# A change to a kernel

A Trainium2 kernel in Tile. Each change is traced through the code before it is run; then its result is given, and at the end why.

## The inputs

The reference program's inputs, by name, type and shape:

~~~text
x: float32 [16, 128, 256]
ctx_512: float32 [16, 128, 128]
itok_BxS2xS_0_7: int32 [16, 128, 128]
L0_attn_W_Q: float32 [16, 256, 64]
L0_attn_b_Q: float32 [16, 64]
L0_attn_W_K: float32 [16, 256, 64]
L0_attn_b_K: float32 [16, 64]
L0_attn_W_V: float32 [16, 256, 64]
L0_attn_b_V: float32 [16, 64]
L0_attn_W_O: float32 [16, 64, 256]
L0_attn_b_O: float32 [256]
L0_xattn_proj_in: float32 [8, 512, 256]
L0_xattn_proj_out: float32 [8, 256, 512]
L0_ffn_router_w: float32 [256, 16]
L0_ffn_wg_r: float32 [16, 256, 64]
L0_ffn_wu_r: float32 [16, 256, 64]
L0_ffn_wd_r: float32 [16, 64, 256]
L0_ffn_wg_s: float32 [2, 256, 128]
L0_ffn_wu_s: float32 [2, 256, 128]
L0_ffn_wd_s: float32 [2, 128, 256]
L1_attn_Wqkv: float32 [256, 768]
L1_attn_Wproj: float32 [256, 256]
L1_attn_bproj: float32 [256]
L1_xattn_Wq: float32 [256, 256]
L1_xattn_bq: float32 [256]
L1_xattn_Wk: float32 [128, 256]
L1_xattn_bk: float32 [256]
L1_xattn_Wv: float32 [128, 256]
L1_xattn_bv: float32 [256]
L1_xattn_Wo: float32 [256, 256]
L1_xattn_bo: float32 [256]
L1_ffn_gate_w: float32 [8, 256]
L1_ffn_gate_b: float32 [8]
L1_ffn_rms_w: float32 [8]
L1_ffn_w1: float32 [8, 256, 512]
L1_ffn_b1: float32 [8, 512]
L1_ffn_w2: float32 [8, 512, 256]
L1_ffn_b2: float32 [8, 256]
~~~

## The kernel

This version passes the check below. Parts that the changes do not touch are left out, as marked.

~~~python
from contextlib import ExitStack
import concourse.bass as bass
import concourse.tile as tile
from concourse import mybir
from concourse.masks import make_identity
from concourse._compat import with_exitstack
F32 = mybir.dt.float32
I32 = mybir.dt.int32
AF = mybir.ActivationFunctionType
ALU = mybir.AluOpType
AX = mybir.AxisListType
P = 128
D = 256
KC = D // P
NB = 16
GB = 4
# ... lines 17 to 38 stand in the diff
            out=x, in_=a["x"][g * GB:(g + 1) * GB].rearrange("b p d -> p b d")
        )
        return x
    def load_w(pool, name, *parts):
        w = pool.tile([P, 2048], F32, tag=pool.name, name=name)
        views, at = [], 0
        for part in parts:
            p_, r, c = part.shape
            v = w[:, at:at + r * c].rearrange("p (r c) -> p r c", r=r)
# ... lines 48 to 69 stand in the diff
    nc.gpsimd.memset(ones, 1.0)
    mhalf = cp.tile([P, GB], F32, tag="mhalf", name="mhalf")
    nc.gpsimd.memset(mhalf, -0.5)
    def keep_where(t, pattern, base, mult, fill):
        nc.gpsimd.affine_select(
            out=t, in_=t, pattern=pattern, compare_op=ALU.is_ge,
            fill=fill, base=base, channel_multiplier=mult,
        )
    def mask(name, fill, width):
        t = cp.tile([P, P], F32, tag=name, name=name)
        nc.gpsimd.memset(t, 3.0e38)
        if width is None:
            keep_where(t, [[-1, P]], 0, 1, fill)
        else:
            keep_where(t, [[-1, P]], width, 1, fill)
            keep_where(t, [[1, P]], width, -1, fill)
# ... lines 86 to 95 stand in the diff
    nc.gpsimd.memset(hm, 1.0)
    keep_where(hm, [[-16, 8]], 0, 1, 0.0)
    keep_where(hm, [[16, 8]], 15, -1, 0.0)
    nc.vector.tensor_tensor(hm4, hm[:, 0:4], hm[:, 4:8], ALU.add)
    nc.vector.tensor_reduce(even, hm.rearrange("p (r k) -> p k r", k=2), AX.X, ALU.add)
    order = cp.tile([P, GB, 16], F32, tag="order", name="order")
    nc.gpsimd.iota(
# ... lines 103 to 122 stand in the diff
    bp1 = spread("L1_attn_bproj")
    bq1 = const("bq1", [P, KC], a["L1_xattn_bq"])
    bk1 = const("bk1", [P, KC], a["L1_xattn_bk"])
    bv1 = spread("L1_xattn_bv")
    bo1 = spread("L1_xattn_bo")
    gw = const("gw", [P, KC, 8], a["L1_ffn_gate_w"])
    gb = spread("L1_ffn_gate_b")
# ... lines 130 to 148 stand in the diff
                nc.scalar.copy(xT[:, c, :], pt)
        return xT
    class Norm:
        def __init__(self, x):
            self.x = x
            self.mv = sp.tile([P, GB, 2], F32, tag="mv", name="mv")
        def bias(self, row):
# ... lines 156 to 162 stand in the diff
            else:
# ... lines 164 to 172 stand in the diff
            rstd = sp.tile([P, GB], F32, tag="rstd", name="rstd")
            nc.gpsimd.tensor_tensor(rstd, ve, mhalf, ALU.pow)
            for b in range(GB):
                nc.vector.tensor_scalar(
                    self.x[:, b, :], self.x[:, b, :],
                    self.mv[:, b, 0:1], rstd[:, b:b + 1], ALU.subtract, ALU.mult,
# ... lines 179 to 395 stand in the diff
        for c in range(KC):
            pq = bank("H")
            project(pq, w, slice(c * P, (c + 1) * P), xT)
            if bias is None:
                nc.vector.tensor_scalar(qT[:, c, :], pq, 0.25, None, ALU.mult)
            else:
                nc.vector.tensor_scalar(
                    qT[:, c, :], pq, bias[:, c:c + 1], 0.25, ALU.add, ALU.mult
                )
# ... lines 405 to 476 stand in the diff
        it = p2.tile([P, GB, P], I32, tag="it", name="it", bufs=1)
        nc.sync.dma_start(
            out=it, in_=a["itok_BxS2xS_0_7"][g * GB:(g + 1) * GB].rearrange("b k s -> k b s")
        )
# ... lines 481 to 503 stand in the diff
                nc.sync.dma_start(
                    out=held[4 * q + r:4 * q + r + 1, :], in_=sums[32 * r:32 * r + 1, :]
                )
            yield 1.0
        gates_of[g] = held
    def ensemble0(x, xT, g):
        gates = {}
        w_exp0 = {}
        def hidden(i):
            e, c = divmod(i, 4)
            if c == 0:
                w_exp0[e] = load_expert0(e)
                gates[e] = p2.tile([P, T], F32, tag="sg", name="gt")
                nc.sync.dma_start(
                    out=gates[e], in_=gates_of[g][e:e + 1, :].to_broadcast([P, T])
                )
            ph = bank("H")
            project(ph, w_exp0[e][0], slice(c * P, (c + 1) * P), xT)
            hT = p3.tile([P, T], F32, tag="hT", name="hT")
            nc.vector.scalar_tensor_tensor(
# ... lines 524 to 530 stand in the diff
        norm.done()
    def small(tag, n=16):
        return p2.tile([P, GB, n], F32, tag=tag, name=tag)
    def narrow(tag):
        return p2.tile([P, GB], F32, tag=tag, name=tag)
    def wide(t, n):
        return t.unsqueeze(2).to_broadcast([P, GB, n])
    def route(xT):
# ... lines 539 to 545 stand in the diff
        nm = narrow("r_nm")
        nc.vector.tensor_reduce(nm, pl, AX.X, ALU.max, negate=True)
        pr = small("r_p")
        nc.vector.tensor_tensor(pr, pl, wide(nm, 16), ALU.add)
        nc.scalar.activation(pr, pr, AF.Exp)
        tot = narrow("r_t")
        nc.vector.tensor_reduce(tot, pr, AX.X, ALU.add)
        nc.vector.reciprocal(tot, tot)
        nc.vector.tensor_tensor(pr, pr, wide(tot, 16), ALU.mult)
        def best(p, k):
            m = narrow(f"r_m{k}")
            nc.vector.tensor_reduce(m, p, AX.X, ALU.max)
            at = small(f"r_at{k}")
            nc.vector.tensor_tensor(at, p, wide(m, 16), ALU.is_equal)
            nc.vector.tensor_tensor(at, at, order, ALU.mult)
            first = narrow(f"r_f{k}")
            nc.vector.tensor_reduce(first, at, AX.X, ALU.min)
            one = small(f"r_o{k}")
            nc.vector.tensor_tensor(one, at, wide(first, 16), ALU.is_equal)
            return m, one
        m1, o1 = best(pr, 1)
        rest = small("r_rest")
        nc.vector.scalar_tensor_tensor(
            out=rest, in0=o1, scalar=-2.0, in1=pr, op0=ALU.mult, op1=ALU.add
        )
        m2, o2 = best(rest, 2)
        den = narrow("r_den")
        nc.vector.tensor_tensor(den, m1, m2, ALU.add)
        nc.vector.tensor_scalar(den, den, 1e-9, None, ALU.add)
        nc.vector.reciprocal(den, den)
        for m, o in ((m1, o1), (m2, o2)):
            nc.vector.tensor_tensor(m, m, den, ALU.mult)
# ... lines 578 to 587 stand in the diff
        nc.sync.dma_start(out=held, in_=comb)
# ... lines 589 to 613 stand in the diff
                    )
# ... lines 615 to 623 stand in the diff
        norm.done()
    def gate1(xT):
# ... lines 626 to 632 stand in the diff
        yield 0.9
        lo = small("g_l", 8)
        nc.vector.tensor_tensor(lo, pl, gb.unsqueeze(1).to_broadcast([P, GB, 8]), ALU.add)
        sq = small("g_s", 8)
        nc.vector.tensor_tensor(sq, lo, lo, ALU.mult)
        ms = narrow("g_ms")
        nc.vector.tensor_reduce(ms, sq, AX.X, ALU.add)
        nc.vector.tensor_scalar(ms, ms, 0.125, EPS_RMS, ALU.mult, ALU.add)
        rs = narrow("g_rs")
        nc.gpsimd.tensor_tensor(rs, ms, mhalf, ALU.pow)
        nc.vector.tensor_tensor(lo, lo, wide(rs, 8), ALU.mult)
        nc.vector.tensor_tensor(
            lo, lo, rms.unsqueeze(1).to_broadcast([P, GB, 8]), ALU.mult
        )
        nm = narrow("g_nm")
        nc.vector.tensor_reduce(nm, lo, AX.X, ALU.max, negate=True)
        nc.vector.tensor_tensor(lo, lo, wide(nm, 8), ALU.add)
        nc.scalar.activation(lo, lo, AF.Exp, scale=2.0)
        g = p2.tile([P, GB], F32, tag="g_g", name="g_g", bufs=4)
        nc.vector.tensor_reduce(g, lo, AX.X, ALU.add)
        nc.vector.reciprocal(g, g)
        den = narrow("g_d")
        nc.vector.tensor_scalar(den, g, 1e-6, None, ALU.add)
        nc.vector.reciprocal(den, den)
        nc.vector.tensor_tensor(g, g, den, ALU.mult)
        return g
    def experts1(x, xT, ng):
        w_exp1 = {}
        def hidden(i):
            e, c = divmod(i, 4)
            if c == 0:
                w_exp1[e] = load_expert1(e)
            ph = bank("H")
            project(ph, w_exp1[e][0], slice(c * P, (c + 1) * P), xT)
            hT = p3.tile([P, T], F32, tag="hT", name="hT")
            nc.scalar.activation(hT, ph, AF.Gelu, bias=b1[:, i:i + 1])
            return hT
        norm = Norm(x)
        for b in range(GB):
            nc.vector.scalar_tensor_tensor(
# ... lines 673 to 704 stand in the diff
        elif number == 3:
            yield from attention1(x, xT)
        elif number == 4:
            yield from cross1(x, xT, g)
        else:
            yield from experts1(x, xT, extra[g])
            nc.sync.dma_start(
# ... lines 712 to 761 stand in the diff
    def chunks(w):
        *lead, k, n = w.shape
        w = w.reshape(*lead, k // P, P, n)
        return np.swapaxes(w, -3, -2)
    def heads(w):
        return np.transpose(w, (1, 0, 2)).reshape(w.shape[1], -1)
    o = {k: v[k] for k in ("x", "ctx_512", "itok_BxS2xS_0_7")}
    for k in ("W_Q", "W_K", "W_V"):
        o[f"L0_attn_{k}"] = chunks(heads(v[f"L0_attn_{k}"]))
    o["L0_attn_W_O"] = chunks(v["L0_attn_W_O"].reshape(-1, D))
    for k in ("b_Q", "b_K"):
        o[f"L0_attn_{k}"] = v[f"L0_attn_{k}"].reshape(8, P).T
    o["L0_attn_b_V"] = v["L0_attn_b_V"].reshape(1, -1)
    o["L0_attn_b_O"] = v["L0_attn_b_O"].reshape(1, -1)
# ... lines 776 to 778 left out
    for k in ("wg_r", "wu_r", "wg_s", "wu_s"):
        o[f"L0_ffn_{k}"] = chunks(heads(v[f"L0_ffn_{k}"]))
    for k in ("wd_r", "wd_s"):
        o[f"L0_ffn_{k}"] = chunks(v[f"L0_ffn_{k}"].reshape(-1, D))
    o["L1_attn_Wqkv"] = chunks(v["L1_attn_Wqkv"])
    o["L1_attn_Wproj"] = chunks(v["L1_attn_Wproj"])
# ... lines 785 to 787 left out
    o["L1_xattn_Wo"] = chunks(v["L1_xattn_Wo"])
# ... lines 789 to 800 left out
def kernel(**inputs):
# ... lines 802 to 804 left out
    arrays, args = {}, {}
    for name, t in _layouts(inputs).items():
        arrays[f"in_{name}"] = t
        args[name] = nc.dram_tensor(
# ... lines 809 to 815 left out
~~~

## The check

Each version is built for the chip and then run in the instruction-level simulator with its race detector on. The run must end, and the outputs must be finite and agree with the reference within bounds. A version can fail by a data race, a semaphore race, a deadlock, NaN or inf, wrong values, a read of memory that it has not written, or a refusal by the build. The simulator fills memory that was never written with NaN and refuses most reads of bytes that still belong to an earlier tile. Tile gives a tile its slot at its first write; tiles of one tag take their slots in the order in which the code first writes them, while other ready work may be reordered; a deadlock over slots is found when the kernel is built.

## Change 1, to the kernel above

~~~diff
--- before.py
+++ after.py
@@ -17,22 +17,28 @@
 NG = NB // GB
 T = GB * P
 NH = 16
-LAG = 2
 EPS = 1e-5
 EPS_RMS = 2.0 ** -23
 @with_exitstack
 def kernel_body(ctx: ExitStack, tc: tile.TileContext, a: dict, out: bass.AP):
     nc = tc.nc
     cp = ctx.enter_context(tc.tile_pool(name="const", bufs=1))
-    wp = ctx.enter_context(tc.tile_pool(name="weights", bufs=3))
+    wp = ctx.enter_context(tc.tile_pool(name="dense", bufs=3))
+    ap = ctx.enter_context(tc.tile_pool(name="attn", bufs=3))
     xp = ctx.enter_context(tc.tile_pool(name="acts", bufs=NG))
     p2 = ctx.enter_context(tc.tile_pool(name="p2", bufs=2))
     p3 = ctx.enter_context(tc.tile_pool(name="p3", bufs=3))
-    dp = ctx.enter_context(tc.tile_pool(name="dram", bufs=2, space=bass.MemoryType.DRAM))
+    p4 = ctx.enter_context(tc.tile_pool(name="p4", bufs=4))
+    dp = ctx.enter_context(tc.tile_pool(name="dram", bufs=NG, space=bass.MemoryType.DRAM))
     sp = ctx.enter_context(tc.tile_pool(name="small", bufs=4))
     ps = ctx.enter_context(tc.tile_pool(name="psum", bufs=2, space=bass.MemoryType.PSUM))
     def bank(tag):
         return ps.tile([P, T], F32, tag=tag, name=f"ps{tag}")
+    def mm(*args, **kw):
+        return tc.keep_in_program_order(nc.tensor.matmul(*args, **kw))
+    def transpose(out_, in_):
+        n = in_.shape[0]
+        return tc.keep_in_program_order(nc.tensor.transpose(out_, in_, ident[:n, :n]))
     def load_x(g):
         x = xp.tile([P, GB, D], F32, tag="x", name="x")
         nc.sync.dma_start(
@@ -48,22 +54,28 @@
             nc.sync.dma_start(out=v, in_=part)
             views.append(v)
             at += r * c
-        return views if len(views) > 1 else views[0]
-    first = ExitStack()
-    f1 = first.enter_context(tc.tile_pool(name="first1", bufs=4))
-    f3 = first.enter_context(tc.tile_pool(name="first3", bufs=1))
-    fz = first.enter_context(tc.tile_pool(name="firstz", bufs=4))
-    f2 = first.enter_context(tc.tile_pool(name="first2", bufs=2))
-    xs = [load_x(0)]
-    wq0 = load_w(f1, "wq0", a["L0_attn_W_Q"])
-    wk0 = load_w(f1, "wk0", a["L0_attn_W_K"])
-    wv0 = load_w(f1, "wv0", a["L0_attn_W_V"])
-    xs += [load_x(g) for g in range(1, NG)]
-    wo0 = load_w(f1, "wo0", a["L0_attn_W_O"])
+        return views
+    def load_quad(j):
+        cols = slice(j * D, (j + 1) * D)
+        return load_w(
+            ap, f"wquad{j}", a["L0_attn_W_Q"][:, :, cols], a["L0_attn_W_K"][:, :, cols],
+            a["L0_attn_W_V"][:, :, cols], a["L0_attn_W_O"][:, 2 * j:2 * j + 2, :],
+        )
     def load_expert0(e):
         return load_w(wp, f"we0_{e}", a["L0_xattn_proj_in"][e], a["L0_xattn_proj_out"][e])
     def load_expert1(e):
         return load_w(wp, f"we1_{e}", a["L1_ffn_w1"][e], a["L1_ffn_w2"][e])
+    def load_experts(t):
+        if t == 0:
+            return load_w(wp, "ws", a["L0_ffn_wg_s"], a["L0_ffn_wu_s"], a["L0_ffn_wd_s"])
+        cols = slice((t - 1) * D, t * D)
+        return load_w(
+            wp, f"wr{t}", a["L0_ffn_wg_r"][:, :, cols], a["L0_ffn_wu_r"][:, :, cols],
+            a["L0_ffn_wd_r"][:, 2 * t - 2:2 * t, :],
+        )
+    xs = [load_x(0)]
+    first_quad = load_quad(0)
+    xs += [load_x(g) for g in range(1, NG)]
     ident = cp.tile([P, P], F32, tag="ident", name="ident")
     make_identity(nc, ident)
     ones = cp.tile([P, P], F32, tag="ones", name="ones")
@@ -86,10 +98,6 @@
         return t
     causal = mask("causal", -100000.0, None)
     band = mask("band", -1000000000.0, 8)
-    half = cp.tile([P, 2], F32, tag="half", name="half")
-    nc.gpsimd.memset(half, 1.0)
-    keep_where(half, [[-64, 2]], 0, 1, 0.0)
-    keep_where(half, [[64, 2]], 63, -1, 0.0)
     hm = cp.tile([P, 8], F32, tag="hm", name="hm")
     hm4 = cp.tile([P, 4], F32, tag="hm4", name="hm4")
     even = cp.tile([P, 2], F32, tag="even", name="even")
@@ -103,20 +111,17 @@
         order, pattern=[[0, GB], [1, 16]], base=-16, channel_multiplier=0,
         allow_small_or_imprecise_dtypes=True,
     )
-    def const(name, shape, src, pool=None):
-        t = (pool or cp).tile(shape, F32, tag=name, name=name)
+    def const(name, shape, src):
+        t = cp.tile(shape, F32, tag=name, name=name)
         nc.gpsimd.dma_start(out=t, in_=src)
         return t
-    def spread(name, pool=None):
+    def spread(name):
         n = a[name].shape[1]
-        return const("b_" + name, [P, n], a[name].to_broadcast([P, n]), pool)
+        return const("b_" + name, [P, n], a[name].to_broadcast([P, n]))
     bq0 = const("bq0", [P, 8], a["L0_attn_b_Q"])
     bk0 = const("bk0", [P, 8], a["L0_attn_b_K"])
-    bk0h = cp.tile([P, 2, 8], F32, tag="bk0h", name="bk0h")
-    for h in range(2):
-        nc.vector.tensor_scalar(bk0h[:, h, :], bk0, half[:, h:h + 1], None, ALU.mult)
-    bv0 = spread("L0_attn_b_V", f3)
-    bo0 = spread("L0_attn_b_O", f3)
+    bv0 = spread("L0_attn_b_V")
+    bo0 = spread("L0_attn_b_O")
     ctxs = cp.tile([P, NB, P], F32, tag="ctx", name="ctx")
     nc.gpsimd.dma_start(out=ctxs, in_=a["ctx_512"].rearrange("b k s -> k b s"))
     rw = const("rw", [P, KC, 16], a["L0_ffn_router_w"])
@@ -130,19 +135,53 @@
     rms = spread("L1_ffn_rms_w")
     b1 = const("b1", [P, 32], a["L1_ffn_b1"])
     b2 = const("b2", [8, D], a["L1_ffn_b2"])
-    b2sum = cp.tile([P, D], F32, tag="b2sum", name="b2sum")
-    pb = bank("H")[:, :D]
-    nc.tensor.matmul(pb, lhsT=ones[0:8, :], rhs=b2, start=True, stop=True)
-    nc.vector.tensor_copy(b2sum, pb)
+    UNTIL = "until"
+    class Stream:
+        def __init__(self, gen):
+            self.gen, self.at, self.can, self.share, self.over = gen, 0.0, None, 0.0, False
+    class Weaver:
+        def __init__(self):
+            self.now = 0.0
+            self.short = []
+        def piece(self, t):
+            t.can = None
+            try:
+                got = next(t.gen)
+            except StopIteration:
+                t.over = True
+                return 0.0
+            if callable(got):
+                t.can = got
+            elif isinstance(got, tuple):
+                t.at = got[1]
+            else:
+                self.now += got
+                return got
+            return 0.0
+        def weave(self, main, side=None, us=(1.0, 1.0)):
+            main.share = 0.0
+            if side is not None:
+                side.share = 0.0
+            while not main.over:
+                mains = [t for t in (main, side) if t is not None and not t.over]
+                free = [t for t in self.short + mains if t.can is None or t.can()]
+                assert free, "nothing can go on"
+                ready = [t for t in free if t.at <= self.now]
+                if ready:
+                    t = min(ready, key=lambda t: (t in mains, t.share))
+                else:
+                    t = min(free, key=lambda t: t.at)
+                t.share += self.piece(t) / us[t is side]
+                if t.over and t in self.short:
+                    self.short.remove(t)
+    weaver = Weaver()
     def transposed(x, xT=None):
         if xT is None:
             xT = xp.tile([P, KC, T], F32, tag="xT", name="xT")
         for c in range(KC):
             pt = bank("H")
             for b in range(GB):
-                nc.tensor.transpose(
-                    pt[:, b * P:(b + 1) * P], x[:, b, c * P:(c + 1) * P], ident
-                )
+                transpose(pt[:, b * P:(b + 1) * P], x[:, b, c * P:(c + 1) * P])
             if c == 0:
                 nc.vector.tensor_copy(xT[:, c, :], pt)
             else:
@@ -156,7 +195,7 @@
             nc.gpsimd.tensor_tensor(
                 self.x, self.x, row.unsqueeze(1).to_broadcast([P, GB, D]), ALU.add
             )
-        def add(self, b, y, scale=None):
+        def add(self, b, y, scale=None, last=True):
             r = self.x[:, b, :]
             if scale is None:
                 nc.vector.tensor_tensor(r, y, r, ALU.add)
@@ -164,9 +203,10 @@
                 nc.vector.scalar_tensor_tensor(
                     out=r, in0=y, scalar=scale, in1=r, op0=ALU.mult, op1=ALU.add
                 )
-            st = sp.tile([P, 6], F32, tag="st", name="st")
-            nc.vector.bn_stats(st, r)
-            nc.vector.bn_aggr(self.mv[:, b, :], st)
+            if last:
+                st = sp.tile([P, 6], F32, tag="st", name="st")
+                nc.vector.bn_stats(st, r)
+                nc.vector.bn_aggr(self.mv[:, b, :], st)
         def done(self):
             ve = sp.tile([P, GB], F32, tag="ve", name="ve")
             nc.vector.tensor_scalar(ve, self.mv[:, :, 1], EPS, None, ALU.add)
@@ -179,217 +219,215 @@
                 )
     def project(pt, w, cols, xT):
         for c in range(KC):
-            nc.tensor.matmul(
-                pt, lhsT=w[:, c, cols], rhs=xT[:, c, :], start=c == 0, stop=c == KC - 1
-            )
-    def softmax(s, mask):
-        if mask is not None:
-            sm = p3.tile([P, 4, P], F32, tag="s", name="sm")
-            nc.vector.tensor_tensor(sm, s, mask.unsqueeze(1).to_broadcast([P, 4, P]), ALU.min)
-            s = sm
-        nmax = sp.tile([P, 4], F32, tag="nmax", name="nmax")
-        nc.vector.tensor_reduce(nmax, s, AX.X, ALU.max, negate=True)
-        e = p3.tile([P, 4, P], F32, tag="p", name="e", bufs=4)
-        total = sp.tile([P, 4], F32, tag="total", name="total")
-        for h in range(4):
+            mm(pt, lhsT=w[:, c, cols], rhs=xT[:, c, :], start=c == 0, stop=c == KC - 1)
+    def values(xT, w, k, evict):
+        v = p3.tile([P, GB, D], F32, tag="v", name="v")
+        for b in range(0, GB, 2):
+            pv = bank("H").rearrange("p (b f) -> p b f", b=2)
+            for i in range(2):
+                for c in range(k):
+                    mm(
+                        pv[:, i, :], lhsT=xT[:, c, (b + i) * P:(b + i + 1) * P],
+                        rhs=w[:, c, :], start=c == 0, stop=c == k - 1,
+                    )
+            evict(v[:, b:b + 2, :], pv)
+            yield 0.86 * k
+        return v
+    def softmax(s, seen):
+        n = 2 * s.shape[2]
+        if seen is not None:
+            sm = p2.tile([P, n, P], F32, tag="s", name="sm")
+            nc.vector.tensor_tensor(
+                sm.rearrange("p (s h) k -> p s h k", s=2), s,
+                seen.unsqueeze(1).unsqueeze(1).to_broadcast([P, 2, n // 2, P]), ALU.min,
+            )
+        nmax = sp.tile([P, n], F32, tag="nmax", name="nmax")
+        if seen is not None:
+            nc.vector.tensor_reduce(nmax, sm, AX.X, ALU.max, negate=True)
+        else:
+            nc.vector.tensor_reduce(
+                nmax.rearrange("p (s h) -> p s h", s=2), s, AX.X, ALU.max, negate=True
+            )
+        e = p3.tile([P, n, P], F32, tag="p", name="e")
+        total = sp.tile([P, n], F32, tag="total", name="total")
+        for h in range(n):
             nc.scalar.activation(
-                e[:, h, :], s[:, h, :], AF.Exp, bias=nmax[:, h:h + 1],
-                accum_out=total[:, h:h + 1],
-            )
-        inv = sp.tile([P, 4], F32, tag="inv", name="inv")
+                e[:, h, :], sm[:, h, :] if seen is not None else s[:, h // (n // 2), h % (n // 2), :],
+                AF.Exp, bias=nmax[:, h:h + 1], accum_out=total[:, h:h + 1],
+            )
+        inv = sp.tile([P, n], F32, tag="inv", name="inv")
         nc.vector.reciprocal(inv, total)
-        nc.gpsimd.tensor_tensor(e, e, inv.unsqueeze(2).to_broadcast([P, 4, P]), ALU.mult)
+        nc.gpsimd.tensor_tensor(e, e, inv.unsqueeze(2).to_broadcast([P, n, P]), ALU.mult)
         return e
     def weights_T(e):
         pt = bank("O").rearrange("p (h q) -> p h q", h=4)
         for h in range(4):
-            nc.tensor.transpose(pt[:, h, :], e[:, h, :], ident)
-        eT = p3.tile([P, 4, P], F32, tag="pt", name="eT", bufs=4)
+            transpose(pt[:, h, :], e[:, h, :])
+        eT = p4.tile([P, 4, P], F32, tag="pt", name="eT")
         nc.scalar.copy(eT, pt)
         return eT
-    def together(first, *steps):
-        for step in steps:
-            tc.add_manual_dep(
-                first.ins, step.ins.name,
-                mybir.DependencyInfo(mybir.DependencyClass.Sync, mybir.DependencyReason.DATA),
-                reason="together",
-            )
-    GAP = "gap"
-    class Stream:
-        def __init__(self, gen, us):
-            self.gen, self.us, self.done, self.at, self.can = gen, us, 0.0, 0.0, None
-    class Weaver:
-        def __init__(self):
-            self.now = 0.0
-            self.short = []
-        def piece(self, t):
-            t.can = None
-            try:
-                got = next(t.gen)
-            except StopIteration:
-                return False
-            if callable(got):
-                t.can = got
-            elif isinstance(got, tuple):
-                t.at = self.now + got[1]
-            else:
-                self.now += got
-                t.done += got
-            return True
-        def weave(self, *streams):
-            live = list(streams)
-            while live:
-                free = [t for t in self.short + live if t.can is None or t.can()]
-                assert free, "nothing can go on"
-                ready = [t for t in free if t.at <= self.now]
-                if ready:
-                    t = min(ready, key=lambda t: (t in live, t.done / t.us))
-                else:
-                    t = min(free, key=lambda t: t.at)
-                if not self.piece(t):
-                    (live if t in live else self.short).remove(t)
-    def pipelined(first, second, units, lag=LAG):
-        ahead = []
-        for u in units:
-            ahead.append((u, (yield from first(u))))
-            if len(ahead) > lag:
-                u0, got = ahead.pop(0)
-                yield from second(u0, got)
-        for u0, got in ahead:
-            yield from second(u0, got)
-    def attention0(x, xT, tag):
+    def attention0(x, xT, g):
         norm = Norm(x)
         norm.bias(bo0)
-        qkv = {}
-        zT = [None] * 4
+        heads = {}
         def project_quad(j):
+            wq, wk, wv, wo = first_quad if g == 0 and j == 0 else load_quad(j)
             qT = p2.tile([P, 2, T], F32, tag="qT", name="qT")
-            kT = f2.tile([P, 2, 2, T], F32, tag="kT", name="kT")
-            v = p2.tile([P, GB, D], F32, tag="v", name="v")
+            kT = p2.tile([P, 2, T], F32, tag="kT", name="kT")
             for i in range(2):
                 c = 2 * j + i
-                cols = slice(c * P, (c + 1) * P)
+                cols = slice(i * P, (i + 1) * P)
                 pq = bank("H")
-                project(pq, wq0, cols, xT)
+                project(pq, wq, cols, xT)
                 nc.vector.tensor_scalar(
                     qT[:, i, :], pq, bq0[:, c:c + 1], 0.125, ALU.add, ALU.mult
                 )
                 pk = bank("H")
-                project(pk, wk0, cols, xT)
-                for h in range(2):
-                    nc.scalar.activation(
-                        kT[:, i, h, :], pk, AF.Identity,
-                        bias=bk0h[:, h, c:c + 1], scale=half[:, h:h + 1],
+                project(pk, wk, cols, xT)
+                nc.scalar.activation(kT[:, i, :], pk, AF.Identity, bias=bk0[:, c:c + 1])
+                yield 3.44
+            def with_bias(v, pv):
+                nc.vector.tensor_tensor(
+                    v, pv, bv0[:, j * D:(j + 1) * D].unsqueeze(1).to_broadcast([P, 2, D]),
+                    ALU.add,
+                )
+            v = yield from values(xT, wv, KC, with_bias)
+            heads[j] = qT, kT, v, wo
+        def scores(j, b):
+            qT, kT, _, _ = heads[j]
+            at = slice(b * P, (b + 1) * P)
+            s = ps.tile([P, 2, T], F32, tag="S", name="psS", bufs=1)[:, :, :D].rearrange(
+                "p s (i k) -> p s i k", i=2
+            )
+            for i in range(2):
+                for k in range(2):
+                    rows = slice(64 * k, 64 * k + 64)
+                    mm(
+                        s[:, k, i, :], lhsT=qT[rows, i, at], rhs=kT[rows, i, at],
+                        start=True, stop=True,
                     )
-                yield 3.44
-            cols = slice(j * D, (j + 1) * D)
-            for b in range(0, GB, 2):
-                pv = bank("H").rearrange("p (b f) -> p b f", b=2)
+            return softmax(s, causal)
+        def output(j, b, zT):
+            po = bank("H")[:, :D]
+            for i in range(2):
+                mm(po, lhsT=zT[:, i, :], rhs=heads[j][3][:, i, :], start=i == 0, stop=i == 1)
+            norm.add(b, po, last=j == 3)
+        yield from project_quad(0)
+        units = [(j, b) for j in range(4) for b in range(GB)]
+        e, eT, zT, at = {}, {}, {}, {}
+        ahead = None
+        for n in range(len(units) + 5):
+            if n < 16:
+                j, b = units[n]
+                e[n] = scores(j, b)
+                at["e", n] = weaver.now + 9.0
+                yield 0.6
+                if b == 0 and j < 3:
+                    ahead = project_quad(j + 1)
+                if ahead is not None:
+                    got = next(ahead, None)
+                    if b == 3:
+                        rest = [t for t in ahead]
+                        got = (got or 0.0) + sum(rest)
+                        ahead = None
+                    yield got
+            m = n - 2
+            if m in e:
+                yield UNTIL, at["e", m]
+                eT[m] = weights_T(e.pop(m))
+                at["t", m] = weaver.now + 2.5
+                yield 0.5
+            m = n - 5
+            if m in zT:
+                yield UNTIL, at["z", m]
+                output(*units[m], zT.pop(m))
+                yield 0.86
+            m = n - 4 if n < 16 else n - 4
+            if m in eT:
+                j, b = units[m]
+                yield UNTIL, at["t", m]
+                pz = bank("O")[:, :D].rearrange("p (c q) -> p c q", c=2)
+                got = eT.pop(m)
                 for i in range(2):
-                    for c in range(KC):
-                        nc.tensor.matmul(
-                            pv[:, i, :], lhsT=xT[:, c, (b + i) * P:(b + i + 1) * P],
-                            rhs=wv0[:, c, cols], start=c == 0, stop=c == KC - 1,
+                    for k in range(2):
+                        h = 2 * i + k
+                        mm(
+                            pz[64 * k:64 * k + 64, i, :],
+                            lhsT=heads[j][2][:, b, 64 * h:64 * h + 64], rhs=got[:, 2 * k + i, :],
+                            start=True, stop=True,
                         )
-                nc.vector.tensor_tensor(
-                    v[:, b:b + 2, :], pv,
-                    bv0[:, cols].unsqueeze(1).to_broadcast([P, 2, D]), ALU.add,
-                )
-                yield 1.72
-            qkv[j] = qT, kT, v
-        def scores(u):
-            j, b = u
-            if b == 0:
-                yield from project_quad(j)
-            qT, kT, _ = qkv[j]
-            s = bank("S").rearrange("p (h k) -> p h k", h=4)
-            at = slice(b * P, (b + 1) * P)
-            for i in range(2):
-                nc.tensor.matmul(
-                    s[:, 2 * i:2 * i + 2, :], lhsT=qT[:, i, at], rhs=kT[:, i, :, at],
-                    start=True, stop=True,
-                )
-            got = softmax(s, causal)
-            yield 0.86
-            return got
-        def values(u, e):
-            j, b = u
-            eT = weights_T(e)
-            yield 0.5
-            pz = bank(tag)[:, :D].rearrange("p (c q) -> p c q", c=2)
-            for h in range(4):
-                nc.tensor.matmul(
-                    pz[64 * (h % 2):64 * (h % 2) + 64, h // 2, :],
-                    lhsT=qkv[j][2][:, b, 64 * h:64 * h + 64], rhs=eT[:, h, :],
-                    start=True, stop=True,
-                )
-            if b == 0:
-                zT[j] = fz.tile([P, 2, T], F32, tag="zT", name="zT")
-            nc.scalar.copy(zT[j][:, :, b * P:(b + 1) * P], pz)
-            yield 0.5
-            if j == 3:
-                po = bank("H")[:, :D]
-                for c in range(8):
-                    nc.tensor.matmul(
-                        po, lhsT=zT[c // 2][:, c % 2, b * P:(b + 1) * P], rhs=wo0[:, c, :],
-                        start=c == 0, stop=c == 7,
-                    )
-                norm.add(b, po)
-                yield 3.5
-        yield from pipelined(scores, values, [(j, b) for j in range(4) for b in range(GB)])
+                zT[m] = p3.tile([P, 2, P], F32, tag="z", name="zT")
+                nc.scalar.copy(zT[m], pz)
+                at["z", m] = weaver.now + 2.5
+                yield 0.6
+        assert not e and not eT and not zT
         norm.done()
-    def attention16(x, qT, kT, v, wo, bo, mask):
+    def attention16(x, qT, kT, v, wo, bo, seen):
         norm = Norm(x)
         norm.bias(bo)
-        zs = {}
-        def scores(u):
-            b, c = u
+        def scores(b, c):
             at = slice(b * P, (b + 1) * P)
-            kb = later["kb"].tile([P, 4, P], F32, tag="kb", name="kb")
+            kb = p2.tile([P, 4, P], F32, tag="kb", name="kb")
             nc.gpsimd.tensor_tensor(
                 kb, kT[:, c, at].unsqueeze(1).to_broadcast([P, 4, P]),
                 hm4.unsqueeze(2).to_broadcast([P, 4, P]), ALU.mult,
             )
-            got = [bank("S") for _ in range(2)]
-            for k, s in enumerate(got):
+            yield UNTIL, weaver.now + 2.0
+            s = ps.tile([P, 2, T], F32, tag="S", name="psS", bufs=1)
+            for k in range(2):
                 rows = slice(64 * k, 64 * k + 64)
-                nc.tensor.matmul(
-                    s, lhsT=qT[rows, c, at], rhs=kb[rows].rearrange("p h k -> p (h k)"),
+                mm(
+                    s[:, k, :], lhsT=qT[rows, c, at], rhs=kb[rows].rearrange("p h k -> p (h k)"),
                     start=True, stop=True,
                 )
-            got = [softmax(s.rearrange("p (h k) -> p h k", h=4), mask) for s in got]
-            yield 0.9
-            return got
-        def values(u, got):
-            b, c = u
-            eT = [weights_T(e) for e in got]
-            yield 1.0
+            return softmax(s.rearrange("p s (h k) -> p s h k", h=4), seen)
+        def weigh(b, c, eT):
             pz = bank("O")[:, :D].rearrange("p (k q) -> p k q", k=2)
             for r in range(4):
                 rows = slice(32 * r, 32 * r + 32)
-                nc.tensor.matmul(
+                mm(
                     pz[rows], lhsT=v[:, b, c * P + 32 * r:c * P + 32 * r + 32],
                     rhs=eT[r // 2][:, 2 * (r % 2):2 * (r % 2) + 2, :],
                     start=True, stop=True,
                 )
             if c == 0:
-                zs[b] = p2.tile([P, 2, P], F32, tag="z", name="zT16")
+                zT[b] = p3.tile([P, 2, P], F32, tag="z", name="zT16")
             half_z = p2.tile([P, P], F32, tag="hz", name="hz")
             nc.scalar.activation(half_z, pz[:, 0, :], AF.Copy, scale=even[:, 0:1])
             nc.vector.scalar_tensor_tensor(
-                out=zs[b][:, c, :], in0=pz[:, 1, :], scalar=even[:, 1:2], in1=half_z,
+                out=zT[b][:, c, :], in0=pz[:, 1, :], scalar=even[:, 1:2], in1=half_z,
                 op0=ALU.mult, op1=ALU.add,
             )
-            yield 0.5
-            if c == 1:
-                po = bank("H")[:, :D]
-                for k in range(KC):
-                    nc.tensor.matmul(
-                        po, lhsT=zs[b][:, k, :], rhs=wo[:, k, :], start=k == 0, stop=k == KC - 1
-                    )
-                norm.add(b, po)
-                yield 0.9
-        yield from pipelined(scores, values, [(b, c) for b in range(GB) for c in range(2)], 1)
+        def output(b):
+            po = bank("H")[:, :D]
+            for k in range(KC):
+                mm(po, lhsT=zT[b][:, k, :], rhs=wo[:, k, :], start=k == 0, stop=k == KC - 1)
+            norm.add(b, po)
+        units = [(b, c) for b in range(GB) for c in range(2)]
+        e, eT, zT, at = {}, {}, {}, {}
+        for n in range(len(units) + 4):
+            if n < 8:
+                e[n] = yield from scores(*units[n])
+                at["e", n] = weaver.now + 14.0
+                yield 1.06
+            m = n - 1
+            if m in e:
+                yield UNTIL, at["e", m]
+                got = e.pop(m)
+                eT[m] = [weights_T(got[:, 4 * k:4 * k + 4, :]) for k in range(2)]
+                at["t", m] = weaver.now + 3.5
+                yield 1.0
+            m = n - 3
+            if ("z", m) in at and units[m][1] == 1:
+                yield UNTIL, at["z", m]
+                output(units[m][0])
+                yield 0.86
+            m = n - 2
+            if m in eT:
+                yield UNTIL, at["t", m]
+                weigh(*units[m], eT.pop(m))
+                at["z", m] = weaver.now + 3.0
+                yield 0.63
         norm.done()
     def queries16(xT, w, bias):
         qT = p2.tile([P, KC, T], F32, tag="qT", name="qT")
@@ -405,72 +443,54 @@
             yield 1.72
         return qT
     def attention1(x, xT):
-        wqkv, wo = w_attn1
+        wqkv, wo = load_w(ap, "wa1", a["L1_attn_Wqkv"], a["L1_attn_Wproj"])
         qT = yield from queries16(xT, wqkv, None)
-        kT = later["p2"].tile([P, KC, T], F32, tag="kT16", name="kT")
+        kT = p2.tile([P, KC, T], F32, tag="kT", name="kT")
         for c in range(KC):
             pk = bank("H")
             project(pk, wqkv, slice(D + c * P, D + (c + 1) * P), xT)
             nc.scalar.copy(kT[:, c, :], pk)
             yield 1.72
-        v = p2.tile([P, GB, D], F32, tag="v", name="v")
-        for b in range(0, GB, 2):
-            pv = bank("H").rearrange("p (b f) -> p b f", b=2)
-            for i in range(2):
-                for c in range(KC):
-                    nc.tensor.matmul(
-                        pv[:, i, :], lhsT=xT[:, c, (b + i) * P:(b + i + 1) * P],
-                        rhs=wqkv[:, c, 2 * D:3 * D], start=c == 0, stop=c == KC - 1,
-                    )
-            nc.scalar.copy(v[:, b:b + 2, :], pv)
-            yield 1.72
+        v = yield from values(xT, wqkv[:, :, 2 * D:3 * D], KC, nc.scalar.copy)
         yield from attention16(x, qT, kT, v, wo, bp1, band)
     def cross1(x, xT, g):
-        wq, wk, wv, wo = w_cross1
-        qT = yield from queries16(xT, wq, bq1)
+        wq, wk, wv, wo = load_w(
+            ap, "wx1", a["L1_xattn_Wq"], a["L1_xattn_Wk"], a["L1_xattn_Wv"], a["L1_xattn_Wo"]
+        )
         pc = bank("H")
         for b in range(GB):
-            nc.tensor.transpose(pc[:, b * P:(b + 1) * P], ctxs[:, g * GB + b, :], ident)
-        cT = p3.tile([P, T], F32, tag="s", name="cT")
-        nc.vector.tensor_copy(cT, pc)
-        kT = later["p2"].tile([P, KC, T], F32, tag="kT16", name="kT")
+            transpose(pc[:, b * P:(b + 1) * P], ctxs[:, g * GB + b, :])
+        cT = p2.tile([P, 1, T], F32, tag="s", name="cT")
+        nc.vector.tensor_copy(cT[:, 0, :], pc)
+        yield 0.5
+        qT = yield from queries16(xT, wq, bq1)
+        kT = p2.tile([P, KC, T], F32, tag="kT", name="kT")
         for c in range(KC):
             pk = bank("H")
-            nc.tensor.matmul(
-                pk, lhsT=wk[:, 0, c * P:(c + 1) * P], rhs=cT, start=True, stop=True
-            )
+            mm(pk, lhsT=wk[:, 0, c * P:(c + 1) * P], rhs=cT[:, 0, :], start=True, stop=True)
             nc.scalar.activation(kT[:, c, :], pk, AF.Identity, bias=bk1[:, c:c + 1])
             yield 0.86
-        v = p2.tile([P, GB, D], F32, tag="v", name="v")
-        for b in range(0, GB, 2):
-            pv = bank("H").rearrange("p (b f) -> p b f", b=2)
-            for i in range(2):
-                nc.tensor.matmul(
-                    pv[:, i, :], lhsT=cT[:, (b + i) * P:(b + i + 1) * P], rhs=wv[:, 0, :],
-                    start=True, stop=True,
-                )
+        def with_bias(v, pv):
             nc.vector.tensor_tensor(
-                v[:, b:b + 2, :], pv, bv1.unsqueeze(1).to_broadcast([P, 2, D]), ALU.add
-            )
-            yield 0.86
+                v, pv, bv1.unsqueeze(1).to_broadcast([P, 2, D]), ALU.add
+            )
+        v = yield from values(cT, wv, 1, with_bias)
         yield from attention16(x, qT, kT, v, wo, bo1, None)
     def accumulate(hidden, down, n, us):
         sums = [bank("M").rearrange("p (b d) -> p b d", b=2) for _ in range(2)]
         acc = [sums[b // 2][:, b % 2, :] for b in range(GB)]
         held = hidden(0)
-        yield 1.72
+        yield us
         for i in range(n):
             ahead = hidden(i + 1) if i + 1 < n else None
+            yield us
             for b in range(GB):
-                got = nc.tensor.matmul(
+                mm(
                     acc[b], lhsT=held[:, b * P:(b + 1) * P], rhs=down(i),
-                    start=i == 0 and b % 2 == 0, stop=i == n - 1,
-                    skip_group_check=True,
-                )
-                if i == 0:
-                    tc.keep_in_program_order(got)
+                    start=i == 0 and b % 2 == 0, stop=i == n - 1, skip_group_check=True,
+                )
             held = ahead
-            yield us
+            yield 1.72
         return acc
     gates_of = {}
     def gates0(g):
@@ -481,23 +501,21 @@
         cx = ctxs[:, g * GB:(g + 1) * GB, :].rearrange("p b s -> p (b s)")
         held = dp.tile([8, T], F32, tag="gates", name="gatesd", bufs=NG)
         for q in range(2):
-            chose, steps = [], []
+            chose = []
             for r in range(4):
-                t = p3.tile([P, T], F32, tag="cw", name="chose", bufs=4)
-                steps.append(nc.vector.scalar_tensor_tensor(
+                t = p4.tile([P, T], F32, tag="cw", name="chose")
+                nc.vector.scalar_tensor_tensor(
                     out=t, in0=it.rearrange("p b s -> p (b s)"), scalar=float(4 * q + r), in1=cx,
                     op0=ALU.is_equal, op1=ALU.mult,
-                ))
+                )
                 chose.append(t)
-            yield GAP, 3.5
+            yield UNTIL, weaver.now + 3.5
             pg = bank("H")
             for r in range(4):
-                step = nc.tensor.matmul(
+                mm(
                     pg[32 * r:32 * r + 32, :], lhsT=ones[:, :32], rhs=chose[r],
                     start=True, stop=True,
                 )
-                if r == 0:
-                    together(step, steps[-1])
             sums = p3.tile([P, T], F32, tag="hT", name="sums")
             nc.scalar.copy(sums, pg)
             for r in range(4):
@@ -524,7 +542,7 @@
                 out=hT, in0=ph, scalar=0.0, in1=gates[e], op0=ALU.max, op1=ALU.mult
             )
             return hT
-        acc = yield from accumulate(hidden, lambda i: w_exp0[i // 4][1][:, i % 4, :], 32, 3.44)
+        acc = yield from accumulate(hidden, lambda i: w_exp0[i // 4][1][:, i % 4, :], 32, 1.72)
         norm = Norm(x)
         for b in range(GB):
             norm.add(b, acc[b])
@@ -539,7 +557,7 @@
         pl = bank("H")[:, :GB * 16].rearrange("p (b e) -> p b e", b=GB)
         for b in range(GB):
             for c in range(KC):
-                nc.tensor.matmul(
+                mm(
                     pl[:, b, :], lhsT=xT[:, c, b * P:(b + 1) * P], rhs=rw[:, c, :],
                     start=c == 0, stop=c == KC - 1,
                 )
@@ -578,10 +596,10 @@
             nc.vector.tensor_tensor(o, o, wide(m, 16), ALU.mult)
         nc.vector.tensor_tensor(o1, o1, o2, ALU.add)
         yield 0.9
-        yield GAP, 9.0
+        yield UNTIL, weaver.now + 9.0
         pt = bank("H")[0:16, :]
         for b in range(GB):
-            nc.tensor.transpose(pt[:, b * P:(b + 1) * P], o1[:, b, :], ident)
+            transpose(pt[:, b * P:(b + 1) * P], o1[:, b, :])
         comb = p3.tile([16, T], F32, tag="hT", name="comb")
         nc.vector.tensor_copy(comb, pt)
         held = dp.tile([16, T], F32, tag="comb", name="combd", bufs=4)
@@ -589,25 +607,25 @@
         yield 0.5
         return held
     def experts0(x, xT, comb):
-        wgr, wur, wdr = w_ffn0
-        wgs, wus, wds = w_shared0
+        w = {}
         def hidden(i):
-            shared = i < 2
-            j = i if shared else i - 2
-            cols = slice(j * P, (j + 1) * P)
+            t = i // 2
+            if i % 2 == 0:
+                w[t] = load_experts(t)
+            cols = slice((i % 2) * P, (i % 2 + 1) * P)
             pg = bank("H")
-            project(pg, wgs if shared else wgr, cols, xT)
+            project(pg, w[t][0], cols, xT)
             pu = bank("H")
-            project(pu, wus if shared else wur, cols, xT)
+            project(pu, w[t][1], cols, xT)
             sg = p2.tile([P, T], F32, tag="sg", name="sg")
             nc.scalar.activation(sg, pg, AF.Silu)
             hT = p3.tile([P, T], F32, tag="hT", name="hT")
-            if shared:
+            if t == 0:
                 nc.vector.tensor_tensor(hT, sg, pu, ALU.mult)
             else:
-                cw = p3.tile([P, T], F32, tag="cw", name="cw", bufs=4)
+                cw = p4.tile([P, T], F32, tag="cw", name="cw")
                 for k in range(2):
-                    e = 2 * j + k
+                    e = 2 * i - 4 + k
                     nc.sync.dma_start(
                         out=cw[k * 64:(k + 1) * 64, :],
                         in_=comb[e:e + 1, :].to_broadcast([64, T]),
@@ -615,9 +633,7 @@
                 nc.vector.tensor_tensor(sg, sg, pu, ALU.mult)
                 nc.gpsimd.tensor_tensor(hT, sg, cw, ALU.mult)
             return hT
-        acc = yield from accumulate(
-            hidden, lambda i: wds[:, i, :] if i < 2 else wdr[:, i - 2, :], 10, 5.16
-        )
+        acc = yield from accumulate(hidden, lambda i: w[i // 2][2][:, i % 2, :], 10, 3.44)
         norm = Norm(x)
         for b in range(GB):
             norm.add(b, acc[b])
@@ -626,7 +642,7 @@
         pl = bank("H")[:, :GB * 8].rearrange("p (b e) -> p b e", b=GB)
         for b in range(GB):
             for c in range(KC):
-                nc.tensor.matmul(
+                mm(
                     pl[:, b, :], lhsT=xT[:, c, b * P:(b + 1) * P], rhs=gw[:, c, :],
                     start=c == 0, stop=c == KC - 1,
                 )
@@ -673,32 +689,30 @@
                 out=x[:, b, :], in0=b2sum, scalar=ng[:, b:b + 1], in1=x[:, b, :],
                 op0=ALU.mult, op1=ALU.add,
             )
-        acc = yield from accumulate(
-            hidden, lambda i: w_exp1[i // 4][1][:, i % 4, :], 32, 3.44
-        )
+        acc = yield from accumulate(hidden, lambda i: w_exp1[i // 4][1][:, i % 4, :], 32, 1.72)
         for b in range(GB):
             norm.add(b, acc[b], ng[:, b:b + 1])
         norm.done()
-    later = {}
-    weaver = Weaver()
-    xTs = [transposed(x) for x in xs]
-    written = [0] * NG
+    xTs = [None] * NG
+    written = [-1] * NG
     extra = [None] * NG
     def tail(number, g):
-        yield GAP, 6.0
-        transposed(xs[g], xTs[g])
+        if number >= 0:
+            yield UNTIL, weaver.now + 7.0
+        xTs[g] = transposed(xs[g], xTs[g])
         yield 0.9
-        if number in (1, 4):
-            yield GAP, 1.5
+        if number == 0:
+            yield from gates0(g)
+        elif number in (1, 4):
+            yield UNTIL, weaver.now + 2.5
             extra[g] = yield from (route if number == 1 else gate1)(xTs[g])
-        written[g] += 1
+        written[g] = number
     def run(number, g):
-        yield lambda: written[g] == number
+        yield lambda: written[g] == number - 1
         x, xT = xs[g], xTs[g]
         if number == 0:
-            yield from attention0(x, xT, "M" if g == 0 else "O")
+            yield from attention0(x, xT, g)
         elif number == 1:
-            yield lambda: g in gates_of
             yield from ensemble0(x, xT, g)
         elif number == 2:
             yield from experts0(x, xT, extra[g])
@@ -712,50 +726,31 @@
                 out=out[g * GB:(g + 1) * GB].rearrange("b p d -> p b d"), in_=x
             )
             return
-        weaver.short.append(Stream(tail(number, g), 1.0))
-    COST = (84.0, 119.0, 53.0, 33.0, 28.0, 110.0)
-    def late_gates(g):
-        yield lambda: weaver.now > 30.0 and (g == 0 or written[g - 1] > 0)
-        yield from gates0(g)
-    def side_by_side(attentions, dense):
-        def chain(layers):
-            for layer in layers:
-                yield from run(*layer)
-        sides = [
-            Stream(chain(layers), share * sum(COST[n] for n, _ in layers))
-            for layers, share in ((attentions, 0.85), (dense, 1.0)) if layers
-        ]
-        weaver.weave(*sides)
-    for g in range(NG):
-        weaver.short.append(Stream(late_gates(g), 1.0))
-    side_by_side([(0, 0)], [])
-    side_by_side([(0, 1)], [(1, 0)])
-    side_by_side([(0, 2)], [(1, 1)])
-    side_by_side([(0, 3)], [(1, 2)])
-    first.close()
-    for name, bufs in (("w4", 4), ("w2", 2), ("p2", 2), ("kb", 3)):
-        later[name] = ctx.enter_context(
-            tc.tile_pool(name="later_" + name, bufs=bufs, reuse_waits="tile")
-        )
-    w_ffn0 = [
-        load_w(later["w4"], n, a[f"L0_ffn_{n}"]) for n in ("wg_r", "wu_r", "wd_r")
-    ]
-    w_shared0 = load_w(
-        later["w4"], "ws", a["L0_ffn_wg_s"], a["L0_ffn_wu_s"], a["L0_ffn_wd_s"]
-    )
-    w_attn1 = load_w(later["w2"], "wa1", a["L1_attn_Wqkv"], a["L1_attn_Wproj"])
-    w_cross1 = load_w(
-        later["w2"], "wx1", a["L1_xattn_Wq"], a["L1_xattn_Wk"], a["L1_xattn_Wv"],
-        a["L1_xattn_Wo"]
-    )
-    side_by_side([], [(1, 3), (2, 0)])
-    side_by_side([(3, 0)], [(2, 1)])
-    side_by_side([(3, 1)], [(2, 2)])
-    side_by_side([(4, 0)], [(2, 3)])
-    side_by_side([(3, 2), (4, 1)], [(5, 0)])
-    side_by_side([(3, 3), (4, 2)], [(5, 1)])
-    side_by_side([(4, 3)], [(5, 2)])
-    side_by_side([], [(5, 3)])
+        weaver.short.append(Stream(tail(number, g)))
+    def chain(*layers):
+        for layer in layers:
+            yield from run(*layer)
+    def sum_biases():
+        pb = bank("H")[:, :D]
+        mm(pb, lhsT=ones[0:8, :], rhs=b2, start=True, stop=True)
+        nc.vector.tensor_copy(b2sum, pb)
+        yield 0.5
+    b2sum = cp.tile([P, D], F32, tag="b2sum", name="b2sum")
+    weaver.short += [Stream(tail(-1, g)) for g in range(NG)]
+    dense = Stream(chain(
+        (1, 0), (2, 0), (1, 1), (2, 1), (1, 2), (2, 2), (1, 3), (2, 3),
+        (5, 0), (5, 1), (5, 2), (5, 3),
+    ))
+    weaver.weave(Stream(chain((0, 0))))
+    weaver.short.append(Stream(sum_biases()))
+    weaver.weave(Stream(chain((0, 1))), dense, (81.0, 110.0))
+    weaver.weave(Stream(chain((0, 2))), dense, (81.0, 106.0))
+    weaver.weave(Stream(chain((0, 3))), dense, (81.0, 106.0))
+    weaver.weave(Stream(chain((3, 0), (4, 0))), dense, (68.0, 110.0))
+    weaver.weave(Stream(chain((3, 1), (4, 1))), dense, (68.0, 106.0))
+    weaver.weave(Stream(chain((3, 2), (4, 2))), dense, (68.0, 106.0))
+    weaver.weave(Stream(chain((3, 3), (4, 3))), dense, (68.0, 110.0))
+    weaver.weave(dense)
 def _layouts(inputs):
     import numpy as np
     v = {k: np.asarray(t) for k, t in inputs.items()}
~~~

### Trace

1. The diff, in order.
- Pools: `weights` becomes `dense` (3 bufs). New pools are `attn` (3 bufs) and `p4` (4 bufs); the `first*` and `later` pools go, and `dram` gets NG bufs.
- `mm` and `transpose` wrap every TensorE instruction in `tc.keep_in_program_order`.
- `load_quad(j)` packs Q, K, V and O slices for one quad into one `[P, 2048]` tile of `attn`. `load_experts` does the same in `dense`.
- `half` and `bk0h` go. `b2sum` is now written by a short stream.
- Weaver, Stream and UNTIL are rewritten.
- `values` and `softmax` take new shapes. Tag S becomes one tile of two banks.
- `attention0` and `attention16` are rewritten as skewed loops.
- `attention1` and `cross1` load their weights from `attn`.
- `accumulate`, `gates0`, `experts0` and the schedule change.

2. PSUM count. H, O and M have 2 bufs of one bank, which is 6. `ps.tile([P, 2, T], F32, tag="S", ..., bufs=1)` is 4 KiB, so 2 banks. The total is 8 of 8, which fits.

3. Do two row tiles meet in one bank in the new scores? `s[:, k, i, :]` with `rows = slice(64 * k, 64 * k + 64)`: k picks both the row tile and the 2 KiB half. Row tile 0 writes bank 0 and row tile 64 writes bank 1, whereas the Trainium skill's PSUM page forbids different row tiles in one bank at once. The indexing keeps them apart. In `attention16`, `s[:, k, :]` does the same.

4. Head order. In attention0, s is `[P, 2, 2, 128]` and n = 2 * 2 = 4; entry h of e is (k, i) = (h // 2, h % 2). The use is `got[:, 2 * k + i, :]` against V columns `64 * h` with h = 2i + k. Rows of head k in chunk i are 64k on, so the indices agree. In `attention16`, n = 8 and `got[:, 4 * k:4 * k + 4, :]` matches the earlier pair of tiles.

5. Accumulation. `start=i == 0 and b % 2 == 0`: b=0 clears the bank's bits, and b=1 finds its own columns clear and overwrites. This needs b=0 first, and `mm` holds the program order.

6. Loop ends in attention0: `range(len(units) + 5)` gives n = 0..20. Unit 15 is transposed at n=17, weighed at n=19 and output at n=20. In attention16, n = 0..11: unit 7 is transposed at 8, weighed at 9 and output at 10. Nothing is left over.

7. Is each quad's `heads` entry present in time? `project_quad` yields four times: two of 3.44, two from `values`. One `next` at b=0,1,2,3, then `rest` exhausts it at b=3, so `heads[j+1]` is set at n = 4j+3, before scores at 4j+4.

8. Small slots.
- `p` (3): at n, units n, n-1, n-2 are live, and unit n-3 was transposed at n-1.
- `pt` (4): attention0 holds 3. attention16 holds 2 + 2, and the older pair was weighed one trip before the next pair is made.
- `v` (3): v[j] is written at n = 4j-2 and last read at 4j+7. v[j+2] is written at 4j+6, needing the slot of v[j-1], last read at 4j+3.
- `qT`, `kT` (2): quad j+1 is projected from n = 4j, and quad j-1's last scores were at n = 4j-1.
These close.

9. Slots of `attn` (3). One tile holds Wq, Wk, Wv and also Wo, so it is live until the last `output` of its quad. For quad 0 that is unit 3, (0, 3), read by `rhs=heads[j][3][:, i, :]` when m = n - 5 = 3, at n = 8. The loads are:
- `first_quad` (quad 0) before the loop, slot 0;
- quad 1 at n = 0, slot 1;
- quad 2 at n = 4, slot 2;
- quad 3 at n = 8, where (j, b) = (2, 0) and `ahead = project_quad(j + 1)`. A fourth tile on three slots must take quad 0's slot.

10. Which comes first inside trip n = 8? In the code's order: `scores(2, 0)`; then `next(ahead)`, which runs `load_quad(3)` and the first `project(pq, wq, cols, xT)` and `project(pk, ...)`; then `weights_T` of unit 6; then `output(0, 3)`. The projection matmuls of quad 3 therefore precede the output matmuls of unit 3 in program order, and both go through `mm`.

11. Could the output matmuls run ahead of the projections? The wrapper `return tc.keep_in_program_order(nc.tensor.matmul(*args, **kw))` pins each. The projection needs the DMA of quad 3; that DMA is the first write of a tile that needs quad 0's slot; the slot is released after all accessors of quad 0, `output(0, 3)` included; and that output stands behind the projection on TensorE. This is a closed cycle: projection → load → release → output → projection.

12. Does another stream break it? The order is fixed inside one generator trip; the weaver only interleaves other streams, and none frees quad 0. It arises with g = 0 already, in the first `weaver.weave(Stream(chain((0, 0))))`. The deferred wo read is the difference: had Wo not been in the quad tile, Wv's role would end in the V projection at n = 2 of the earlier quad, well before.

13. Remaining places. `dense` (3): `accumulate` calls `hidden(i+1)` before `down(i)`, so at most two expert tiles are needed together, and the third slot is spare. M: both banks are read by `norm.add` before the same dense chain asks again. `b2sum` is written by a short stream, which goes ahead of main streams, well before `experts1`. The cross1 `cT` shares tag `s` (2) and cross1 passes `seen` None, so no `sm` competes there. No second finding.

14. Weighing. The wait cycle over the `attn` slots is independent of timing, arises in the first group, and precedes any numeric result, being found when the build allocates slots. The values and banks traced hold. The forecast is a deadlock at build, resting on `keep_in_program_order` ordering the pinned TensorE instructions as its name says.

Verdict before the run: it deadlocks (chance of passing: 6 in 100).

### Result

The version deadlocked.

~~~text
DeadlockException: Deadlock detected!
Tile wquad3_563 (needed by I-564, InstDMACopy from kernel.py::54) is waiting for a slot of tag 'attn' of pool 'attn' (bufs=3); all of that tag's slots are held by wquad0_86, wquad1_265, wquad2_387.
Tile chose_1044 (needed by I-1045, InstTensorScalarPtr from kernel.py::507) is waiting for a slot of tag 'cw' of pool 'p4' (bufs=4); all of that tag's slots are held by chose_1000, chose_994, chose_996, chose_998.
Tile we0_3_1335 (needed by I-1336, InstDMACopy from kernel.py::54) is waiting for a slot of tag 'dense' of pool 'dense' (bufs=3); all of that tag's slots are held by we0_0_1098, we0_1_1135, we0_2_1202.
Tile it_2153 (needed by I-2154, InstDMACopy from kernel.py::498) is waiting for a slot of tag 'it' (without tag= or offset=, a tile's tag is its name) of pool 'p2' (bufs=1); all of that tag's slots are held by it_991.
If the tiles on a line above must be live at the same time, raise bufs= for their tag or give some of them another tag.
  line 807, in kernel: with tile.TileContext(nc) as tc:
~~~

## Trying a fix

Steps 9 to 11 name it: wquad3_563 waits for an attn slot (bufs=3) held by wquad0_86, wquad1_265 and wquad2_387. The cw, dense and it lines trail behind it. Outputting unit 3 before load_quad(3) frees quad 0 without a fourth buffer.

~~~diff
--- before.py
+++ after.py
@@ -318,4 +318,9 @@
         ahead = None
         for n in range(len(units) + 5):
+            m = n - 5
+            if m in zT:
+                yield UNTIL, at["z", m]
+                output(*units[m], zT.pop(m))
+                yield 0.86
             if n < 16:
                 j, b = units[n]
@@ -338,9 +343,4 @@
                 at["t", m] = weaver.now + 2.5
                 yield 0.5
-            m = n - 5
-            if m in zT:
-                yield UNTIL, at["z", m]
-                output(*units[m], zT.pop(m))
-                yield 0.86
             m = n - 4 if n < 16 else n - 4
             if m in eT:
~~~

Unit 3 is weighed in trip 7, so its output can open trip 8, ahead of load_quad(3) and its projections. Every output still follows its weighing by one trip, and the z slots are freed sooner. No space is added. The remaining risk is a second fault that this deadlock hid, most likely cw tiles shared by gates0 and experts0, where the 3.5 wait leaves little room in the pinned order. Chance of passing: 82 in 100.

The patched version passed the check.

The run confirms that with the output block at the head of the trip the build finds no deadlock and the check passes; the patched version was not run on a chip. The patch cures the fault for the check and leaves `bufs=3` alone. It gives up the scores, quad projection and `weights_T` that stood between a unit's weighing and its output. The feared second fault over the `cw` tiles did not show.

## Why change 1 failed

The deciding rule comes from the code and the message: a tile's slot is freed only after all its accessors, and where every TensorE instruction is pinned, as here, those instructions keep their written order. Where a new tile takes over the old tile's slot, a pinned reader of the old tile must therefore be written before the first pinned matmul that needs the new tile.

Before the change `wq0`, `wk0`, `wv0` and `wo0` were each loaded once, into the four buffers of `first1`, and `attention0` loaded no weights inside its loop. No slot had to change hands there.

On a chip. The build stops while the instructions are being ordered, so no program exists and nothing reaches a chip.

The trace in hindsight. Steps 9 to 11 decided it: the slots, the trip and the four-link cycle recount correctly.

Step 12 is false in "would end in the V projection at n = 2 of the earlier quad". For quad 0, `yield from project_quad(0)` finishes before the loop, so its V projection ends before n = 0. For later quads it ends at b = 3 of the earlier quad, since `values` issues its second pair on the fourth `next`.

Step 11 took the meaning of `keep_in_program_order` from its name; its body is not printed. The deadlock, and the pass of the patched version, which only moves the output block, are consistent with that reading. The trace named no second fault, and none showed.

To carry over. When a weight tile gains a later reader, such as an output projection packed in with Q, K and V, and TensorE instructions are pinned in program order, check that the tile's last pinned reader is written before the first matmul that needs the load taking over its slot.
